# A change to a kernel

A Trainium2 kernel in raw Bass. Each change is traced through the code before it is run; then its result is given, and at the end why.

## The inputs

From the reference program:

~~~python
kernel_name = 'mk_adj_ffn_d2_adj_r2_1c24be'
~~~

The reference program's inputs, by name, type and shape:

~~~text
x: float32 [4096, 128]
adj: float32 [4096, 4096]
L0_gnn_W_in1: float32 [128, 256]
L0_gnn_b_in1: float32 [256]
L0_gnn_W_out1: float32 [256, 256]
L0_gnn_b_out1: float32 [256]
L0_gnn_W_self1: float32 [128, 256]
L0_gnn_b_self1: float32 [256]
L0_gnn_g1: float32 [256]
L0_gnn_be1: float32 [256]
L0_gnn_W_in2: float32 [256, 128]
L0_gnn_b_in2: float32 [128]
L0_gnn_W_out2: float32 [128, 128]
L0_gnn_b_out2: float32 [128]
L0_gnn_W_self2: float32 [256, 128]
L0_gnn_b_self2: float32 [128]
L0_gnn_g2: float32 [128]
L0_gnn_be2: float32 [128]
L0_ffn_gate_w: float32 [128, 8]
L0_ffn_gate_b: float32 [8]
L0_ffn_w1: float32 [8, 128, 512]
L0_ffn_b1: float32 [8, 512]
L0_ffn_w2: float32 [8, 512, 128]
L0_ffn_b2: float32 [8, 128]
L1_gnn_W: float32 [128]
L1_ffn_route_id: int32 [64]
L1_ffn_Wi: float32 [256, 128]
L1_ffn_bi: float32 [256]
L1_ffn_Wr: float32 [2, 16, 256, 256]
L1_ffn_br: float32 [2, 16, 256]
L1_ffn_Ws: float32 [2, 1, 256, 256]
L1_ffn_bs: float32 [2, 1, 256]
L1_ffn_Wo: float32 [128, 256]
L1_ffn_bo: float32 [128]
~~~

## The kernel

This version passes the check below. Parts that the changes do not touch are left out, as marked.

~~~python
from contextlib import ExitStack
import concourse.bass as bass
from concourse import mybir
F32 = mybir.dt.float32
BF16 = mybir.dt.bfloat16
I8 = mybir.dt.int8
I32 = mybir.dt.int32
U32 = mybir.dt.uint32
ALU = mybir.AluOpType
ACT = mybir.ActivationFunctionType
AX = mybir.AxisListType
ds = bass.ds
P = 128
N = 4096
D = 128
DH = 256
NT = N // P
BT = 4
BW = BT * P
NB = N // BW
HT = NT // 2
HALF = HT * BW
QT = NT // 4
QUART = QT * BW
E1 = 8
F1 = 512
FK = F1 // P
CAP = -(-5 * N // (4 * E1))
CT = CAP // P
EPARTS = ((0, 3), (3, CT))
CHUNKS = ((0, 3), (3, 6), (6, 10), (10, 16), (16, 24), (24, 32))
FIRST = 1
XC = 4
XT = NT // XC
ROW = D + 2
E2 = 16
SEG = N // 64
SB = BW // SEG
KH = DH // P
# ... lines 40 to 46 stand in the diff
EPS = 1e-8
LN_EPS = 1e-5
GELU_SCALE = -4096.0
SUM_MAX = 4.0 / 4096.0 / THRESH
EMPTY_SCALE = -1024.0
INF = float("inf")
BIG = 1.0e4
NOWHERE = 1.0e6
CW = 2048
NC = HALF // CW
def build(nc, A, out):
    ctx = ExitStack()
    with ctx:
# ... lines 60 to 63 left out
        def sem(name):
            return ctx.enter_context(nc.semaphore(name))
        thr_d = nc.dram_tensor("thr_d", [NB, BW], F32).ap()
        disp_d = nc.dram_tensor("disp_d", [E1 * CAP, ROW], F32).ap()
        y_d = nc.dram_tensor("y_d", [N, D], F32).ap()
        ring = [[sb(f"ring{s}{h}", [P, HALF]) for h in range(2)] for s in range(2)]
        S = sb("S", [P, NT * D])
        U = sb("U", [P, NT * D])
        R = sb("R", [P, NT * D])
        ident = sb("ident", [P, P])
        ones = sb("ones", [P, P])
        onesb = sb("onesb", [P, P], BF16)
        tri = sb("tri", [P, P], BF16)
# ... lines 77 to 83 left out
        wgate = sb("wgate", [P, E1])
        rb = sb("rb", [P, NT])
        ne = sb("ne", [P, NT])
        neg_half = sb("neg_half", [P, 8])
# ... lines 88 to 93 left out
        ve = small[:, 32:40]
        rstd = small[:, 40:48]
# ... lines 96 to 99 left out
        work = sb("work", [P, WORK])
        def part(at, n):
            return work[:, at:at + n]
        pA, thr, aT = [part(BW * i, BW) for i in range(3)]
        hT = [part(BW * i, BW) for i in (3, 4)]
        own = part(5 * BW, BW)
        z1 = part(6 * BW, BT * DH)
        h1T = part(8 * BW, KH * BW)
        junk = part(10 * BW, CW // 4).bitcast(I8)
        p2T, xb, o2, hnT, msk = [part(BW * i, BW) for i in range(5)]
        thr2 = [part(BW * (5 + i), BW) for i in range(2)]
        rows = part(7 * BW, BT * ROW)
# ... lines 112 to 123 stand in the diff
        at += 16
        rb4 = part(at, 4)
        assert at + 4 <= WORK
# ... lines 127 to 140 stand in the diff
        e_hm = U[:, CAP:(1 + FK) * CAP]
        e_y = [R[:, CAP * i:CAP * (i + 1)] for i in range(2)]
        e_lim, e_sub = [R[:, CAP * (2 + i):CAP * (3 + i)] for i in range(2)]
        e_odd = R[:, CAP * 4:CAP * 5].bitcast(I32)
        e_prob = [R[:, CAP * 5 + 8 * i:CAP * 5 + 8 * i + CT] for i in range(2)]
        w_i = part(at, DH)
        at += DH
        w_s = part(at, L2 * KH * DH)
        at += L2 * KH * DH
        w_o = part(at, KH * D)
        at += KH * D
        b_o = part(at, D)
        at += D
        b_i = part(at, KH)
        b_r = part(at + KH, L2 * KH * E2)
        at += KH + L2 * KH * E2
        b_s = part(at, L2 * KH)
        w_g = part(at + L2 * KH, 1)
        at += L2 * KH + 1
        route_sb = part(at, N // SEG)[0:1].bitcast(I32)
        assert at + N // SEG <= WORK
        F2_INPUTS = [(w_i, "WiT"), (w_s, "WsT"), (w_o, "WoT"), (b_o, "bo_bc"), (b_i, "bi"), (b_r, "br"), (b_s, "bs"),
# ... lines 163 to 169 stand in the diff
        def group_rows(g, m):
            at = m * BW + g * SH % SB * SEG
            return (h_b, h_a)[g * SH // SB][:, at:at + SH * SEG]
        def turned(k, g, pair, m):
            if k == NB:
                return (T, PA)[g % 2][m][:, pair * P:(pair + 1) * P]
            return T[g % 2][:, (pair * KH + m) * P:(pair * KH + m + 1) * P]
        b_last = small[:, 48:48 + L2 * KH * SB].rearrange("p (lm s) -> p lm s", lm=L2 * KH, s=SB)
        last_w = [ring[1][0][:, KH * DH * i:KH * DH * (i + 1)] for i in range(L2 * SB)]
        raw = [U[:, KH * BW + KH * DH * WS + BW * i:KH * BW + KH * DH * WS + BW * (i + 1)] for i in range(2)]
        mv3 = e_rows[0][:, 0:2 * NT]
        rstd3, nm3, ve3 = [e_rows[0][:, NT * i:NT * (i + 1)] for i in range(2, 5)]
        def tiles(ap, n=BT, w=D):
            return ap.rearrange("p (t d) -> p t d", t=n, d=w)
        AW = 2 * BW
        acc = R[:, 0:AW]
        fill = U[:, 0:10 * ROW]
# ... lines 187 to 195 left out
        WEIGHTS = ((t_in1T, "W_in1T"), (t_out1, "W_out1"), (t_in2T, "W_in2T"), (t_out2, "W_out2"),
                   (t_bin1, "b_in1_rep"), (t_bin2, "b_in2_rep"), (t_bs1, "b_self1_bc"), (t_bs2, "b_self2_bc"),
                   (b_all[:, :], "b_out1_bc"), (b_us[:, D:2 * D], "b_out2_bc"), (W_s1[:, :], "W_self1"),
                   (W_us[:, :, D:2 * D], "W_self2"), (gb1[:, :], "gb1"), (wgate[:, :], "gate_w"))
        zeros = U[:, 10 * ROW:10 * ROW + BW]
        FREE = -(-(10 * ROW + BW) // BW)
        NZ = N * D // (P * BW)
        FILLED = 16 * (NZ + 4)
        mv0, rstd0, ve0, st0 = z1[:, 0:2 * NT], z1[:, 2 * NT:3 * NT], z1[:, 3 * NT:4 * NT], z1[:, 4 * NT:10 * NT]
        PA = [pb(f"PA{i}", [P, BW]) for i in range(2)]
        SR = pb("SR", [P, BW])
        SM = pb("SM", [P, BW])
        T = [pb(f"T{i}", [P, BW]) for i in range(2)]
        O = [pb(f"O{i}", [P, BW]) for i in range(2)]
        HB = [PA[0], PA[1], SR, SM]
        LB = [SR, SM, O[0], O[1]]
# ... lines 212 to 215 left out
        s_const = sem("s_const")
# ... lines 217 to 224 left out
        s_ind = sem("s_ind")
# ... lines 226 to 245 left out
        s_ve = sem("s_ve")
# ... lines 247 to 252 left out
        s_thr2 = [sem(f"s_thr2{i}") for i in range(2)]
        s_clean2 = sem("s_clean2")
        s_quart2 = sem("s_quart2")
        s_agg2 = sem("s_agg2")
        s_p2 = sem("s_p2")
        s_t2 = sem("s_t2")
        s_t2u = sem("s_t2u")
        s_mv2 = sem("s_mv2")
# ... lines 261 to 270 stand in the diff
        s_cum = sem("s_cum")
        s_idx = sem("s_idx")
        s_sc = sem("s_sc")
        s_rin = [sem(f"s_rin{i}") for i in range(2)]
        s_ein = [sem(f"s_ein{i}") for i in range(2)]
        s_xTp = sem("s_xTp")
        s_xT = sem("s_xT")
        s_h1 = sem("s_h1")
# ... lines 279 to 284 left out
        s_yin = [sem(f"s_yin{c}") for c in range(len(CHUNKS))]
# ... lines 286 to 295 left out
        s_mv4 = sem("s_mv4")
        s_rstd4 = sem("s_rstd4")
# ... lines 298 to 316 left out
        def load_quarter(eng, M, b, slot, q):
            at = q % 2 * QUART
            eng.dma_start(ring[slot][q // 2][:, at:at + QUART],
                          M[ds(b, 1), :, q * QUART:(q + 1) * QUART].rearrange("o p n -> (o p) n")).then_inc(s_ring[slot][q], 16)
# ... lines 321 to 329 left out
        def alone(eng):
            eng.sem_inc(ticks[eng], 1)
        adjc, adjT = A["adj_cols"], A["adjT_cols"]
        x_t = A["x"].rearrange("(t p) d -> p t d", p=P)
# ... lines 334 to 336 left out
        def store_half(eng, h):
            n = BT // 2
            at = (NB - 1) * BT + h * n
            eng.dma_start(out_t[:, at:at + n, :], tiles(ob[:, h * n * D:(h + 1) * n * D], n)).then_inc(s_last[h], 16)
        block = ctx.enter_context(nc.Block())
        @block.sync
        def _(sp):
            for c in range(XC):
                sp.dma_start(tiles(S[:, c * XT * D:(c + 1) * XT * D], XT), x_t[:, XT * c:XT * (c + 1), :]).then_inc(s_xin[c], 16)
            for q in range(4):
                load_quarter(sp, adjc, blk(0), 0, q)
            for dst, name in WEIGHTS:
                sp.dma_start(dst, A[name]).then_inc(s_wts, 16)
# ... lines 350 to 356 left out
            def empty_buffers(k, q):
# ... lines 358 to 360 left out
                if k == 3:
                    n = E1 * CAP // 4
# ... lines 363 to 381 left out
            def block_inputs(j, slot):
                sp.wait_ge(s_clean2, j - 1)
                alone(sp)
                sp.dma_start(thr2[slot][:, :], thr_d[ds(j, 1), :].to_broadcast([P, BW])).then_inc(s_thr2[slot], 16)
            def load_xb(j):
                sp.wait_ge(s_x1, j + 1)
                alone(sp)
                sp.dma_start(tiles(xb), x_t[:, ds(j * BT, BT), :]).then_inc(s_xb, 16)
            def tail_inputs():
                sp.wait_ge(s_u2u, 2 * NB)
                sp.wait_ge(s_own, NB)
                sp.dma_start(g2, A["g2_bc"]).then_inc(s_wts2, 16)
                sp.dma_start(be2, A["be2_bc"]).then_inc(s_wts2, 16)
                sp.dma_start(gbc, A["gate_b_bc"]).then_inc(s_wts2, 16)
            def refill2(j, slot):
                for n, q in enumerate(ORDER2):
                    if n < 3:
                        sp.wait_ge(s_quart2, (j - 2) * 3 + n + 1)
                    else:
                        sp.wait_ge(s_agg2, j - 1)
# ... lines 402 to 407 left out
                block_inputs(j, slot)
            for j in range(2, NB):
                refill2(j, 1 - j % 2)
            load_xb(NB - 2)
            for n, q in enumerate(ORDER2):
                if n < 3:
                    sp.wait_ge(s_quart2, (NB - 2) * 3 + n + 1)
                else:
# ... lines 416 to 421 stand in the diff
            sp.dma_start(ring[0][1][:, 0:QUART], A["Wr"][1, :, 0:QUART]).then_inc(s_ring[0][2], 16)
            sp.wait_ge(s_sc, 16 * NT)
            def load_expert(e, par):
                if e >= 2:
# ... lines 426 to 435 stand in the diff
            for dst, name in F2_INPUTS:
                sp.dma_start(dst, A[name]).then_inc(s_wts3, 16)
            for e in range(2, E1):
                load_expert(e, e % 2)
            for par in range(2):
                sp.wait_ge(s_sc2[par], 16 * CT * E1 // 2)
            for c, (lo, hi) in enumerate(CHUNKS):
                sp.dma_start(tiles(R[:, lo * D:hi * D], hi - lo), y_t[:, lo:hi, :]).then_inc(s_yin[c], 16)
# ... lines 444 to 458 left out
        def _(act):
            def check(k, q):
# ... lines 461 to 466 left out
                for col in range(q * NC // 2, (q + 1) * NC // 2):
                    src = ring[slot][col // NC][:, col % NC * CW:(col % NC + 1) * CW]
                    act.drain()
                    last = nc.scalar.activation(junk, src, ACT.Gelu, scale=GELU_SCALE, accum_out=csum[slot][:, col:col + 1])
                if q == 3:
                    last.then_inc(s_cnt, 1)
            def empty_cols(k):
# ... lines 474 to 477 left out
                nc.scalar.activation(U[:, cols_of(k)], SR[:, :], ACT.Relu, bias=ones[:, 0:1], scale=EMPTY_SCALE).then_inc(s_ind, 1)
            def evac_hT(k):
                act.wait_ge(s_hTp, k + 1)
                nc.scalar.copy(hT[k % 2], T[0][:, :]).then_inc(s_hT, 1)
            def bias_rows(k):
                if k == 0:
                    act.wait_ge(s_wts, 16 * len(WEIGHTS))
                    act.wait_ge(s_wready, 1)
                    act.wait_ge(s_hn, XC)
# ... lines 487 to 491 left out
            def normalise(k):
                act.wait_ge(s_rstd, k + 1)
                alone(act)
                for t in range(BT):
                    zt = z1[:, t * DH:(t + 1) * DH]
                    last = nc.scalar.activation(zt, zt, ACT.Identity, bias=nm[:, t:t + 1], scale=rstd[:, t:t + 1])
                last.then_inc(s_z, 1)
            def relu_h1(k):
                act.wait_ge(s_zT, k + 1)
                for f in range(KH):
                    last = nc.scalar.activation(h1T[:, f * BW:(f + 1) * BW], T[f][:, :], ACT.Relu,
                                                bias=gb1[:, KH + f:KH + f + 1], scale=gb1[:, f:f + 1])
                last.then_inc(s_h1T, 1)
            act.wait_ge(s_const, 1)
# ... lines 506 to 526 left out
            def step2(k, slot, rnd, prev, nxt):
                if not prev:
                    return
                act.wait_ge(s_agg2, k)
# ... lines 531 to 533 left out
                nc.scalar.copy(hnT, T[1][:, :]).then_inc(s_hn2T, 1)
                act.wait_ge(s_l2, k)
                nc.scalar.activation(ex, lg, ACT.Exp).then_inc(s_ex, 1)
            peeled(act, step2, lambda k: step2(k, 0, 0, True, False))
            def expert(e, par):
                act.wait_ge(s_xTp, e + 1)
                nc.scalar.copy(e_xT[:, 0:BW], T[0][:, :])
                nc.scalar.copy(e_xT[:, BW:CAP], T[1][:, 0:CAP - BW]).then_inc(s_xT, 1)
                for q in range(2 * FK):
                    f, c = q // 2, q % 2
                    act.wait_ge(s_h1, e * (2 * FK) + q + 1)
                    nc.scalar.activation(e_hm[:, f * CAP + c * CAP // 2:f * CAP + (c + 1) * CAP // 2], HB[q % 4][:, 0:CAP // 2],
                                         ACT.Relu, bias=e_b1[par][:, f:f + 1]).then_inc(s_hm, 1)
            for e in range(E1):
                act.wait_ge(s_ein[e % 2], (e // 2 + 1) * 64)
# ... lines 549 to 559 left out
            def step3(k, slot, rnd, prev, nxt):
# ... lines 561 to 570 left out
                nc.scalar.copy(hT3, T[1][:, :]).then_inc(s_hT3, 1)
# ... lines 572 to 575 left out
                if k == NB:
                    for g in range(NG):
                        act.wait_ge(s_la, g + 1)
                        alone(act)
                        rows = group_rows(g, 0)
                        nc.scalar.activation(rows, rows, ACT.Relu).then_inc(s_l, 1)
                    return
                for n in range(L2 * SB):
# ... lines 584 to 589 left out
                    for m in range(KH):
                        src = turned(k, n // SH, s % SH // 2, m)[:, s % 2 * SEG:(s % 2 + 1) * SEG]
# ... lines 592 to 600 left out
        def _(pool):
            nc.gpsimd.memset(ident[:, :], 0.0)
            nc.gpsimd.memset(onesb[:, :], 1.0)
            nc.gpsimd.memset(ones[:, :], 1.0)
            nc.gpsimd.memset(neg_half[:, 0:8], -0.5)
            pool.drain()
            nc.gpsimd.affine_select(out=ident[:, :], in_=ident[:, :], compare_op=ALU.not_equal, fill=1.0, base=0,
                                    pattern=[[-1, P]], channel_multiplier=1)
            nc.gpsimd.affine_select(out=tri[:, :], in_=onesb[:, :], compare_op=ALU.is_ge, fill=0.0, base=0,
                                    pattern=[[1, P]], channel_multiplier=-1).then_inc(s_const, 1)
# ... lines 611 to 613 left out
            nc.gpsimd.memset(tiles(fill, 10, ROW)[:, :, D + 1], NOWHERE).then_inc(s_zero, 1)
            def inv_sqrt(n, var, s_in, at_in, s_out, nth, ve=ve, rstd=rstd):
                pool.wait_ge(s_in, at_in)
                alone(pool)
                nc.gpsimd.tensor_scalar(ve[:, 0:n], var, LN_EPS, 0.0, ALU.add, ALU.add).then_inc(s_ve, 1)
                pool.wait_ge(s_ve, nth)
                alone(pool)
                nc.gpsimd.tensor_tensor(rstd[:, 0:n], ve[:, 0:n], neg_half[:, 0:1].to_broadcast([P, n]), ALU.pow).then_inc(s_out, 1)
            mv8 = tiles(mv[:, :], 8, 2)
            for c in range(XC):
                some = slice(c * XT, (c + 1) * XT)
                inv_sqrt(XT, tiles(mv0, NT, 2)[:, some, 1], s_mv0, c + 1, s_rstd0, c + 1, ve0[:, some], rstd0[:, some])
            def empty_rows(k):
                pool.wait_ge(s_ind, k + 1)
# ... lines 628 to 631 left out
                nc.gpsimd.tensor_tensor(U[:, cols_of(k)], U[:, cols_of(k)], hT[k % 2], ALU.mult).then_inc(s_neh, 1)
            def add_bias(k):
                pool.wait_ge(s_pre0, k + 1)
                alone(pool)
                z4 = tiles(z1, BT, DH)
                nc.gpsimd.tensor_tensor(z4, z4, b_all[:, :].unsqueeze(1).to_broadcast([P, BT, DH]), ALU.add).then_inc(s_pre, 1)
            def moments(k):
                pool.wait_ge(s_mv, k + 1)
                alone(pool)
                nc.gpsimd.tensor_scalar(ve[:, 0:BT], mv8[:, 0:BT, 1], LN_EPS, 0.0, ALU.add, ALU.add).then_inc(s_ve, 1)
                pool.wait_ge(s_ve, XC + k + 1)
                alone(pool)
                nc.gpsimd.tensor_tensor(rstd[:, 0:BT], ve[:, 0:BT], neg_half[:, 0:1].to_broadcast([P, BT]), ALU.pow)
                pool.drain()
                nc.gpsimd.tensor_tensor(nm, nm, rstd[:, 0:BT], ALU.mult).then_inc(s_rstd, 1)
            def own_T2(k):
# ... lines 648 to 650 left out
                nc.gpsimd.tensor_tensor(tiles(own), tiles(U[:, at]), ne[:, blk(k) * BT:(blk(k) + 1) * BT].unsqueeze(2).to_broadcast([P, BT, D]), ALU.mult)
# ... lines 652 to 656 left out
                if k > 0:
                    moments(k - 1)
                else:
                    pool.wait_ge(s_wready, 1)
                add_bias(k)
                if k > 0:
                    own_T2(k - 1)
            moments(NB - 1)
# ... lines 665 to 679 stand in the diff
                    nc.gpsimd.indirect_dma_start(disp_d, bass.IndirectOffsetOnAxis(ap=idx[:, t:t + 1], axis=0),
                                                 rows[:, t * ROW:(t + 1) * ROW], None,
                                                 bounds_check=E1 * CAP - 1, oob_is_err=False).then_inc(s_sc, 16)
            peeled(pool, step2, lambda k: step2(k, 0, 0, True, False))
            for i in range(E1 // 2):
                for par in range(2):
                    for n, (lo, hi) in enumerate(EPARTS):
                        pool.wait_ge(s_y, i * 4 + par * 2 + n + 1)
                        alone(pool)
                        for q in range(lo, hi):
                            nc.gpsimd.indirect_dma_start(y_d, bass.IndirectOffsetOnAxis(ap=e_idx[par][:, q:q + 1], axis=0),
                                                         e_y[par][:, q * D:(q + 1) * D], None,
                                                         bounds_check=N - 1, oob_is_err=False).then_inc(s_sc2[par], 16)
            for c, (lo, hi) in enumerate(CHUNKS):
# ... lines 694 to 700 stand in the diff
                    power.then_inc(s_rstd3, 1)
                else:
                    power.then_inc(s_pow3, 1)
                    pool.wait_ge(s_pow3, c - FIRST + 1)
                    alone(pool)
                    nc.gpsimd.tensor_tensor(nm3[:, lo:hi], nm3[:, lo:hi], rstd3[:, lo:hi], ALU.mult).then_inc(s_rstd3, 1)
# ... lines 707 to 713 stand in the diff
                if k == NB:
                    return
                pool.wait_ge(s_out, k + 1)
                alone(pool)
                nc.gpsimd.dma_start(out_t[:, ds((k - 1) * BT, BT), :], tiles(ob)).then_inc(s_stored, 16)
            peeled(pool, step3, lambda k: step3(k, 0, 0, True, False))
        @block.vector
        def _(dve):
            mv8 = tiles(mv[:, :], 8, 2)
            def stats(tile_of, n):
                for t in range(n):
                    nc.vector.bn_stats(st6[:, 6 * t:6 * t + 6], tile_of(t))
                dve.drain()
                for t in range(n):
                    last = nc.vector.bn_aggr(mv8[:, t, :], st6[:, 6 * t:6 * t + 6])
                return last
# ... lines 730 to 733 left out
            nc.vector.memset(small[:, 20:24], 0.0).then_inc(s_clean2, 2)
            nc.vector.memset(rw_, 0.0).then_inc(s_x1, 1)
            def normalise_x(c):
                dve.wait_ge(s_rstd0, c + 1)
                alone(dve)
                for t in range(c * XT, (c + 1) * XT):
                    tile = S[:, t * D:(t + 1) * D]
                    last = nc.vector.tensor_scalar(tile, tile, mv0[:, 2 * t:2 * t + 1], rstd0[:, t:t + 1], ALU.subtract, ALU.mult)
                last.then_inc(s_hn, 1)
            for c in range(XC):
                dve.wait_ge(s_xin[c], 16)
                alone(dve)
                for t in range(c * XT, (c + 1) * XT):
                    nc.vector.bn_stats(st0[:, 6 * t:6 * t + 6], S[:, t * D:(t + 1) * D])
# ... lines 748 to 753 left out
            normalise_x(XC - 1)
            def reduce_half(dst, slot, h):
                nc.vector.tensor_reduce(dst, ring[slot][h].rearrange("p (t c) -> p c t", t=HT, c=BW), AX.X, ALU.add)
# ... lines 757 to 810 left out
            def masked_sums(k):
                X = U[:, cols_of(k)]
# ... lines 813 to 839 left out
            def mask_if_needed(k):
# ... lines 841 to 846 left out
                with dve.If(flag > 0):
                    dve.wait_ge(s_ind, k + 1)
# ... lines 849 to 877 left out
            def out_tiles(k, some):
                dve.wait_ge(s_pre, k + 1)
                alone(dve)
                for t in some:
# ... lines 882 to 887 left out
                    nc.vector.scalar_tensor_tensor(zt, bank[:, 0:DH], rbp[k % 2][:, t:t + 1], zt, ALU.mult, ALU.add).then_inc(s_o1u, 1)
                dve.drain()
            def moments(k):
                stats(lambda t: z1[:, t * DH:(t + 1) * DH], BT)
                dve.drain()
                nc.vector.tensor_scalar(nm, mv8[:, 0:BT, 0], -1.0, None, ALU.mult).then_inc(s_mv, 1)
            def layer2_inputs(k):
                dve.drain()
                for u in range(2):
                    dve.wait_ge(s_u2, k * 2 + u + 1)
                    alone(dve)
                    src = O[u].rearrange("p (t c) -> p t c", t=2, c=2 * D)
                    cols = slice(blk(k) * BW + u * 2 * D, blk(k) * BW + (u + 1) * 2 * D)
                    nc.vector.tensor_tensor(tiles(U[:, cols], 2), src[:, :, 0:D], b_us[:, 0:D].unsqueeze(1).to_broadcast([P, 2, D]), ALU.add)
                    nc.vector.tensor_tensor(tiles(R[:, cols], 2), src[:, :, D:2 * D], b_us[:, D:2 * D].unsqueeze(1).to_broadcast([P, 2, D]),
                                            ALU.add).then_inc(s_u2u, 1)
            def collect(k):
# ... lines 905 to 908 left out
                nc.vector.tensor_tensor(aT, PA[k % 2][:, :], U[:, cols_of(k)], ALU.add).then_inc(s_aT, 1)
# ... lines 910 to 951 left out
            nc.vector.tensor_copy(W_us[:, :, 0:D], tiles(O[1][:, 0:2 * D], KH))
# ... lines 953 to 958 left out
            layer2_inputs(NB - 1)
            dve.wait_ge(s_own, NB)
            dve.drain()
            def mask2(j, slot, landed):
                for q in range(4):
                    dve.wait_ge(s_ring[slot][q], landed)
                    alone(dve)
                flag = dve.value_load(flags[0:1, ds(j, 1)], min_val=0, max_val=2 * P)
# ... lines 967 to 986 stand in the diff
                nc.vector.tensor_copy(rb4, rb[:, ds(j * BT, BT)])
                dve.wait_ge(s_t2, k + 1)
                alone(dve)
                dve.drain()
                for t in range(BT):
                    c = slice(t * D, (t + 1) * D)
# ... lines 993 to 1003 stand in the diff
                x1 = S[:, ds(j * BW, BW)]
                nc.vector.scalar_tensor_tensor(x1, o2, 0.0, xb, ALU.max, ALU.add).then_inc(s_x1, 1)
                dve.drain()
            def route(k):
                j = k - 1
# ... lines 1009 to 1060 stand in the diff
                alone(dve)
                mask2(k + 1, slot, n_rnd * 16 + 64)
                route(k)
            for k in range(1, NB - 1):
                step2(k, k % 2, (k + 1) // 2)
            for k in (NB - 1, NB):
                add_branch(k)
                route(k)
            dve.wait_ge(s_agg2, NB)
# ... lines 1070 to 1075 left out
            def expert(e, par, rnd):
                er = tiles(e_rows[par], CT, ROW)
                def read(n):
# ... lines 1079 to 1081 left out
                    return nc.vector.tensor_tensor(tiles(e_y[par][:, lo * D:hi * D], hi - lo), tiles(O[n][:, 0:(hi - lo) * D], hi - lo),
                                                   e_b2[par].unsqueeze(1).to_broadcast([P, hi - lo, D]), ALU.add)
                def scale(n):
                    for q in range(*EPARTS[n]):
                        yq = e_y[par][:, q * D:(q + 1) * D]
                        nc.vector.tensor_scalar(yq, yq, e_prob[par][:, q:q + 1], None, ALU.mult)
                    dve.drain()
                def finite(n, between=None):
                    lo, hi = EPARTS[n]
                    y, odd, lim, sub = [v[:, lo * D:hi * D] for v in (e_y[par], e_odd, e_lim, e_sub)]
                    nc.vector.tensor_scalar(odd, y, 0.0, 0.0, ALU.mult, ALU.not_equal)
# ... lines 1093 to 1096 left out
                    nc.vector.scalar_tensor_tensor(sub, y, INF, lim, ALU.is_le, ALU.mult)
# ... lines 1098 to 1102 left out
                if rnd is not None:
                    dve.wait_ge(s_sc2[par], rnd * (16 * CT))
                    alone(dve)
                nc.vector.tensor_copy(e_prob[par], er[:, :, D])
                nc.vector.tensor_copy(e_idx[par], er[:, :, D + 1])
# ... lines 1108 to 1110 left out
                if e < E1 - 1:
# ... lines 1112 to 1117 left out
            for e in range(E1):
                expert(e, e % 2, e // 2 if e >= 2 else None)
            dve.wait_ge(s_wts3, 16 * len(F2_INPUTS))
            for l in range(L2):
                for kk in range(KH):
                    diag = w_s[:, (l * KH + kk) * DH + kk * P:(l * KH + kk) * DH + (kk + 1) * P]
                    nc.vector.tensor_tensor(diag, diag, ident[:, :], ALU.add)
# ... lines 1125 to 1127 left out
            def add_y(c):
                cols = slice(CHUNKS[c][0] * D, CHUNKS[c][1] * D)
                dve.wait_ge(s_yin[c], 16)
                nc.vector.tensor_tensor(R[:, cols], R[:, cols], S[:, cols], ALU.add)
# ... lines 1132 to 1175 left out
            def relu_rows(k, g):
# ... lines 1177 to 1179 left out
                for m in range(KH):
                    src = (T, PA)[g % 2][m][:, 0:SH * SEG]
# ... lines 1182 to 1186 left out
                rows = group_rows(g, KH - 1)
                nc.vector.tensor_scalar(rows, rows, 0.0, None, ALU.max).then_inc(s_lv, 1)
            def step3(k):
                dve.wait_ge(s_oTt, k + 1)
                alone(dve)
                nc.vector.tensor_tensor(x3, T[0][:, :], R[:, ds((k - 1) * BW, BW)], ALU.add).then_inc(s_x3, 1)
                dve.drain()
                stats(lambda t: x3[:, t * D:(t + 1) * D], BT).then_inc(s_mv4, 1)
                for n in (range(2) if k < NB else range(10, 13)):
                    stage_w(k, n)
                dve.wait_ge(s_rstd4, k)
# ... lines 1198 to 1228 left out
                if k < NB:
                    dve.wait_ge(s_fin, k)
                    alone(dve)
                    nc.vector.tensor_tensor(ob, T[0][:, :], x3, ALU.add).then_inc(s_out, 1)
                else:
                    for h in range(2):
# ... lines 1235 to 1237 left out
                        nc.vector.tensor_tensor(ob[:, at], T[h][:, at], x3[:, at], ALU.add).then_inc(s_out, 1)
# ... lines 1239 to 1242 left out
        def _(pe):
            def first_block_tiles():
                pe.wait_ge(s_const, 1)
# ... lines 1246 to 1264 left out
            def raw_sums(k):
                pe.wait_ge(s_part, k + 1)
                if k > 0:
                    pe.wait_ge(s_ind, k)
# ... lines 1269 to 1272 left out
            def sum_verdict(k):
                pe.wait_ge(s_bad, k + 1)
                nc.tensor.matmul(SM[0:1, 2 * BT:2 * BT + 1], bad, ones[:, 0:1], start=True, stop=True).then_inc(s_flag, 1)
            def products(X, slot, lo, hi, s_quarter, order=range(NT), bank=None):
                out_T = PA[slot if bank is None else bank]
                for n in range(lo, hi):
                    t = order[n]
                    mm = nc.tensor.matmul(out_T[:, :], X[:, t * D:(t + 1) * D], ring[slot][t // HT][:, (t % HT) * BW:(t % HT + 1) * BW],
                                          start=n == 0, stop=n == NT - 1)
                    if n % QT == QT - 1 and n < NT - 1:
                        mm.then_inc(s_quarter, 1)
                return mm
# ... lines 1285 to 1295 left out
            def turn_h(k):
                if k >= 2:
                    pe.wait_ge(s_h1T, k - 1)
                for t in range(BT):
                    at = blk(k) * BW + t * P
                    last = nc.tensor.transpose(T[0][:, t * P:(t + 1) * P], S[:, at:at + P], ident[:, :])
                last.then_inc(s_hTp, 1)
            def turn_z(k):
                pe.wait_ge(s_z, k + 1)
                pe.wait_ge(s_hT, min(k + 2, NB))
                for f in range(KH):
                    for t in range(BT):
                        last = nc.tensor.transpose(T[f][:, t * P:(t + 1) * P], z1[:, t * DH + f * P:t * DH + (f + 1) * P], ident[:, :])
# ... lines 1309 to 1331 left out
            def step(k):
# ... lines 1333 to 1336 left out
                for n, piece in L1_PIECES:
                    products(S, k % 2, done, n, s_quart)
                    piece(k)
                    done = n
                products(S, k % 2, done, NT, s_quart).then_inc(s_agg, 1)
            first_block_tiles()
            raw_sums(0)
            sum_verdict(0)
            pe.wait_ge(s_hn, XC)
            for k in range(NB):
                step(k)
            def tail_a(k):
                pe.wait_ge(s_p2, k + 2)
                pe.wait_ge(s_t2u, k)
                for t in range(BT):
# ... lines 1352 to 1360 stand in the diff
                for t in range(BT):
                    last = nc.tensor.matmul(SR[:, t * E1:(t + 1) * E1], hnT[:, t * P:(t + 1) * P], wgate[:, :], start=True, stop=True)
# ... lines 1363 to 1369 stand in the diff
                if not prev:
                    products(U, sl, 0, 4, s_quart2, ROWS2, slot)
                    out_rows(NB - 1, (0, 1))
                    products(U, sl, 4, 9, s_quart2, ROWS2, slot)
                    out_rows(NB - 1, (2, 3))
                    products(U, sl, 9, 18, s_quart2, ROWS2, slot)
# ... lines 1376 to 1381 stand in the diff
                    return
                pe.wait_ge(s_clean2, k + 1)
# ... lines 1384 to 1396 stand in the diff
                tail_c(k)
                tail_d(k)
            peeled(pe, step2, last2)
            def turn_rows(par, rnd):
                pe.wait_ge(s_rin[par], rnd * 16 + 16)
                xr = e_rows[par]
                for q in range(CT):
                    bank, c = (T[0], q) if q < BT else (T[1], 0)
                    last = nc.tensor.transpose(bank[:, c * P:(c + 1) * P], xr[:, q * ROW:q * ROW + D], ident[:, :])
                last.then_inc(s_xTp, 1)
            def expert(e, par, rnd, more):
                pe.wait_ge(s_ein[par], rnd * 64 + 64)
                pe.wait_ge(s_xT, e + 1)
                for q in range(2 * FK):
                    f, c = q // 2, q % 2
                    pe.wait_ge(s_hm, e * (2 * FK) + q + 1)
                    nc.tensor.matmul(HB[q % 4][:, 0:CAP // 2], e_w1[par][:, f * P:(f + 1) * P], e_xT[:, c * CAP // 2:(c + 1) * CAP // 2],
                                     start=True, stop=True).then_inc(s_h1, 1)
                if more:
                    turn_rows(1 - par, rnd + par)
                pe.wait_ge(s_hm, e * (2 * FK) + 2 * FK + 4)
                pe.wait_ge(s_ye, e + 1)
                for bank, (lo, hi) in zip(O, EPARTS):
                    for q in range(lo, hi):
                        c = q - lo
                        for f in range(FK):
                            mm = nc.tensor.matmul(bank[:, c * D:(c + 1) * D], e_hm[:, f * CAP + q * P:f * CAP + (q + 1) * P],
                                                  e_w2[par][:, f * D:(f + 1) * D], start=f == 0, stop=f == FK - 1)
                    mm.then_inc(s_yp, 1)
            pe.wait_ge(s_idx, NB)
            keep_warm(7, S[:, 0:BW], PA[0])
            turn_rows(0, 0)
            for e in range(E1):
                expert(e, e % 2, e // 2, e < E1 - 1)
            pe.wait_ge(s_yin[0], 16)
            keep_warm(3, e_w1[0], PA[0])
            def products3(k, slot, lo, hi):
                for t in range(lo, hi):
                    for c, (first, _) in enumerate(CHUNKS):
# ... lines 1436 to 1442 left out
                    mm = nc.tensor.matmul(PA[slot][:, :], S[:, t * D:(t + 1) * D], ring[1][t // HT][:, (t % HT) * BW:(t % HT + 1) * BW],
                                          start=t == 0, stop=t == NT - 1)
                    if t % QT == QT - 1 and t < NT - 1:
                        mm.then_inc(s_quart3, 1)
                return mm
            def turn_sum(k):
                pe.wait_ge(s_oT, k + 2)
                pe.wait_ge(s_out, k)
                for t in range(BT):
                    last = nc.tensor.transpose(T[0][:, t * P:(t + 1) * P], oT[:, t * P:(t + 1) * P], ident[:, :])
                last.then_inc(s_oTt, 1)
            def turn_hn3(k):
                pe.wait_ge(s_hn3, k)
                for t in range(BT):
                    last = nc.tensor.transpose(T[1][:, t * P:(t + 1) * P], hn3[:, t * P:(t + 1) * P], ident[:, :])
# ... lines 1458 to 1463 left out
            def routed(k, g):
                l, half = g * SH // SB, g % (SB // SH)
                src = (h_a, h_b)[l]
# ... lines 1467 to 1522 left out
def kernel(**inputs):
# ... lines 1524 to 1573 left out
    arrays, A = {}, {}
    for name, a in L.items():
        a = _np.ascontiguousarray(a)
        arrays[f"in_{name}"] = a
        A[name] = nc.dram_tensor(f"in_{name}", a.shape, _mybir.dt.from_np(a.dtype), kind="ExternalInput").ap()
# ... lines 1579 to 1582 left out
~~~

## The check

Each version is built for the chip and then run in the instruction-level simulator with its race detector on. The run must end, and the outputs must be finite and agree with the reference within bounds. A version can fail by a data race, a semaphore race, a deadlock, NaN or inf, wrong values, a read of memory that it has not written, or a refusal by the build. The simulator fills memory that was never written with NaN and refuses most reads of bytes that still belong to an earlier tile.

## Change 1, to the kernel above

~~~diff
--- before.py
+++ after.py
@@ -40,7 +40,7 @@
 L2 = 2
 SH = SB // 2
 NG = L2 * SB // SH
-RAW_AT = (5, 8, 13)
+RAW_AT = (5, 8, 15)
 ORDER2 = (1, 2, 3, 0)
 ROWS2 = [t for q in ORDER2[:3] for t in range(q * QT, (q + 1) * QT)] + list(range(BT, QT)) + list(range(BT))
 THRESH = 1e-6
@@ -112,12 +112,12 @@
         at = 7 * BW + BT * ROW
         g2, be2 = part(at, D), part(at + D, D)
         at += 2 * D
-        lg, ex, sc, cw, w8, cofs, gbc = [part(at + 32 * i, 32) for i in range(7)]
-        at += 224
-        lmax, esum, slot_f, tok = [part(at + 4 * i, 4) for i in range(4)]
-        at += 16
-        off = part(at, 5 * E1)
-        at += 5 * E1
+        lg, ex, sc, cw, w8, ends, gbc, shift = [part(at + 32 * i, 32) for i in range(8)]
+        at += 256
+        lmax, esum, slot_f, tok, over, limit = [part(at + 4 * i, 4) for i in range(6)]
+        at += 24
+        off, placed, gsum = [part(at + E1 * i, E1) for i in range(3)]
+        at += 3 * E1
         idx = part(at, BT).bitcast(U32)
         at += 4
         oh = part(at, 16).bitcast(BF16)
@@ -127,14 +127,14 @@
         at = 0
         e_rows = [part(at + CT * ROW * i, CT * ROW) for i in range(2)]
         at += 2 * CT * ROW
-        e_w1 = [part(at + F1 * i, F1) for i in range(2)]
-        at += 2 * F1
-        e_w2 = [part(at + F1 * i, FK * D) for i in range(2)]
-        at += 2 * FK * D
-        e_b2 = [part(at + D * i, D) for i in range(2)]
-        at += 2 * D
-        e_b1 = [part(at + FK * i, FK) for i in range(2)]
-        at += 2 * FK
+        early = 7 * BW - (F1 + FK * D + D + FK)
+        assert early >= at + F1 + FK * D and early >= 4 * BW
+        e_w1 = [part(early, F1), part(at, F1)]
+        e_w2 = [part(early + F1, FK * D), part(at + F1, FK * D)]
+        at = 7 * BW
+        e_b2 = [part(early + F1 + FK * D, D), part(at, D)]
+        e_b1 = [part(early + F1 + FK * D + D, FK), part(at + D, FK)]
+        at += D + FK
         e_idx = [part(at + 8 * i, CT).bitcast(U32) for i in range(2)]
         at += 16
         e_xT = U[:, 0:CAP]
@@ -163,7 +163,6 @@
                      (w_g, "gnn_W"), (route_sb[:, :], "route")]
         oT, x3, hn3, hT3, ob = [part(BW * i, BW) for i in range(5)]
         h_b = part(5 * BW, KH * BW)
-        assert 7 * BW <= 2 * CT * ROW + 2 * F1 + 2 * FK * D + 2 * D + 2 * FK + 16
         h_a = U[:, 0:KH * BW]
         WS = 4
         wst = [U[:, KH * BW + KH * DH * i:KH * BW + KH * DH * (i + 1)] for i in range(WS)]
@@ -261,10 +260,10 @@
         s_rstd2 = sem("s_rstd2")
         s_xb = sem("s_xb")
         s_x1 = sem("s_x1")
-        s_hn2 = sem("s_hn2")
         s_hn2p = sem("s_hn2p")
         s_hn2T = sem("s_hn2T")
         s_lg = sem("s_lg")
+        s_gsum = sem("s_gsum")
         s_l2 = sem("s_l2")
         s_ex = sem("s_ex")
         s_oh = sem("s_oh")
@@ -416,6 +415,14 @@
                     sp.wait_ge(s_agg2, NB - 1)
                 load_quarter(sp, adjT, 0, 1, q)
             load_xb(NB - 1)
+            def load_weights(e, par):
+                sp.dma_start(e_w1[par], A["w1"][ds(e, 1)].rearrange("o p f -> (o p) f")).then_inc(s_ein[par], 16)
+                sp.dma_start(e_w2[par], A["w2"][ds(e, 1)].rearrange("o p f -> (o p) f")).then_inc(s_ein[par], 16)
+                sp.dma_start(e_b1[par], A["b1"][ds(e, 1)].rearrange("o p f -> (o p) f")).then_inc(s_ein[par], 16)
+                sp.dma_start(e_b2[par], A["b2_bc"][ds(e, 1)].rearrange("o p f -> (o p) f")).then_inc(s_ein[par], 16)
+            sp.wait_ge(s_clean2, NB)
+            alone(sp)
+            load_weights(0, 0)
             sp.wait_ge(s_agg2, NB)
             sp.wait_ge(s_sc, 16 * (NT - BT))
             sp.dma_start(ring[0][0][:, :], A["Wr"][0]).then_inc(s_ring[0][0], 16)
@@ -426,10 +433,8 @@
                     sp.wait_ge(s_ye, e)
                     alone(sp)
                 sp.dma_start(tiles(e_rows[par], CT, ROW), disp_t[:, ds(e * CT, CT), :]).then_inc(s_rin[par], 16)
-                sp.dma_start(e_w1[par], A["w1"][ds(e, 1)].rearrange("o p f -> (o p) f")).then_inc(s_ein[par], 16)
-                sp.dma_start(e_w2[par], A["w2"][ds(e, 1)].rearrange("o p f -> (o p) f")).then_inc(s_ein[par], 16)
-                sp.dma_start(e_b1[par], A["b1"][ds(e, 1)].rearrange("o p f -> (o p) f")).then_inc(s_ein[par], 16)
-                sp.dma_start(e_b2[par], A["b2_bc"][ds(e, 1)].rearrange("o p f -> (o p) f")).then_inc(s_ein[par], 16)
+                if e > 0:
+                    load_weights(e, par)
             load_expert(0, 0)
             load_expert(1, 1)
             sp.dma_start(ring[0][1][:, QUART:HALF], A["Wr"][1, :, QUART:HALF]).then_inc(s_ring[0][3], 16)
@@ -665,15 +670,17 @@
             own_T2(NB - 1)
             pool.wait_ge(s_u2u, 2 * NB)
             nc.gpsimd.iota(w8, pattern=[[0, BT], [-1, E1]], base=E1, channel_multiplier=0, allow_small_or_imprecise_dtypes=True)
-            nc.gpsimd.iota(cofs, pattern=[[0, BT], [CAP, E1]], base=-1, channel_multiplier=0, allow_small_or_imprecise_dtypes=True)
-            nc.gpsimd.iota(tok, pattern=[[P, BT]], base=0, channel_multiplier=1, allow_small_or_imprecise_dtypes=True)
-            nc.gpsimd.memset(off[:, 0:E1], 0.0).then_inc(s_const, 1)
+            nc.gpsimd.iota(ends, pattern=[[0, BT], [CAP, E1]], base=CAP - 1, channel_multiplier=0, allow_small_or_imprecise_dtypes=True)
+            nc.gpsimd.iota(off, pattern=[[CAP, E1]], base=-1, channel_multiplier=0, allow_small_or_imprecise_dtypes=True)
+            nc.gpsimd.iota(tok, pattern=[[P, BT]], base=0, channel_multiplier=1, allow_small_or_imprecise_dtypes=True).then_inc(s_const, 1)
             pool.wait_ge(s_fill, FILLED)
             def step2(k, slot, rnd, prev, nxt):
                 if not prev:
                     return
-                inv_sqrt(BT, mv8[:, 0:BT, 1], s_mv2, k * 2 - 1, s_rstd2, k * 2 + 7 + XC)
-                inv_sqrt(BT, mv8[:, 0:BT, 1], s_mv2, k * 2, s_rstd2, k * 2 + 8 + XC)
+                for nth in (2 * k - 1, 2 * k):
+                    pool.wait_ge(s_mv2, nth)
+                    alone(pool)
+                    nc.gpsimd.tensor_tensor(rstd[:, 0:BT], ve[:, 0:BT], neg_half[:, 0:1].to_broadcast([P, BT]), ALU.pow).then_inc(s_rstd2, 1)
                 pool.wait_ge(s_idx, k)
                 alone(pool)
                 for t in range(BT):
@@ -694,7 +701,7 @@
                 pool.wait_ge(s_mv3, c + 1)
                 alone(pool)
                 nc.gpsimd.tensor_scalar(ve3[:, lo:hi], tiles(mv3, NT, 2)[:, lo:hi, 1], LN_EPS, 0.0, ALU.add, ALU.add).then_inc(s_ve, 1)
-                pool.wait_ge(s_ve, c + 25 + XC)
+                pool.wait_ge(s_ve, c + 9 + XC)
                 alone(pool)
                 power = nc.gpsimd.tensor_tensor(rstd3[:, lo:hi], ve3[:, lo:hi], neg_half[:, 0:1].to_broadcast([P, hi - lo]), ALU.pow)
                 if c < FIRST:
@@ -707,7 +714,7 @@
             def step3(k, slot, rnd, prev, nxt):
                 if not prev:
                     return
-                inv_sqrt(BT, mv8[:, 0:BT, 1], s_mv4, k, s_rstd4, k + 24 + XC + len(CHUNKS))
+                inv_sqrt(BT, mv8[:, 0:BT, 1], s_mv4, k, s_rstd4, k + 8 + XC + len(CHUNKS))
                 pool.wait_ge(s_hn3, k)
                 alone(pool)
                 nc.gpsimd.tensor_tensor(tiles(x3), tiles(x3), b_o.unsqueeze(1).to_broadcast([P, BT, D]), ALU.add).then_inc(s_x3b, 1)
@@ -967,20 +974,19 @@
                 with dve.If(flag > 0):
                     mask_block(slot, thr2[slot], msk)
                 dve.drain().then_inc(s_clean2, 1)
-            def lnorm(k, which, src, dst_of):
-                stats(src, BT).then_inc(s_mv2, 1)
+            def lnorm_stats(src):
+                stats(src, BT)
+                dve.drain()
+                nc.vector.tensor_scalar(ve[:, 0:BT], mv8[:, 0:BT, 1], LN_EPS, None, ALU.add).then_inc(s_mv2, 1)
+            def lnorm_scale(k, which):
                 dve.wait_ge(s_rstd2, k * 2 - 1 + which)
                 alone(dve)
-                for t in range(BT):
-                    last = nc.vector.tensor_scalar(dst_of(t), src(t), mv8[:, t, 0:1], rstd[:, t:t + 1],
-                                                   ALU.subtract, ALU.mult)
-                return last
-            def bc3(ap):
-                return ap.unsqueeze(1).to_broadcast([P, BT, D])
             def e3(ap):
                 return tiles(ap, BT, E1)
             def bce(ap):
                 return ap.unsqueeze(2).to_broadcast([P, BT, E1])
+            def bct(ap):
+                return ap.unsqueeze(1).to_broadcast([P, BT, E1])
             rows3 = tiles(rows, BT, ROW)
             def add_branch(k):
                 j = k - 1
@@ -993,11 +999,14 @@
                     last = nc.vector.scalar_tensor_tensor(o2[:, c], T[0][:, c], rb4[:, t:t + 1], R[:, ds(j * BW + t * D, D)], ALU.mult, ALU.add)
                 last.then_inc(s_t2u, 1)
                 dve.drain()
-                lnorm(k, 0, lambda t: o2[:, t * D:(t + 1) * D], lambda t: o2[:, t * D:(t + 1) * D])
-                dve.drain()
-                nc.vector.tensor_tensor(tiles(o2), tiles(o2), bc3(g2), ALU.mult)
-                dve.drain()
-                nc.vector.tensor_tensor(tiles(o2), tiles(o2), bc3(be2), ALU.add)
+                ot = [o2[:, t * D:(t + 1) * D] for t in range(BT)]
+                lnorm_stats(lambda t: ot[t])
+                for t in range(BT):
+                    nc.vector.scalar_tensor_tensor(ot[t], ot[t], mv8[:, t, 0:1], g2, ALU.subtract, ALU.mult)
+                dve.drain()
+                lnorm_scale(k, 0)
+                for t in range(BT):
+                    nc.vector.scalar_tensor_tensor(ot[t], ot[t], rstd[:, t:t + 1], be2, ALU.mult, ALU.add)
                 dve.drain()
                 dve.wait_ge(s_xb, k * 16)
                 alone(dve)
@@ -1009,52 +1018,63 @@
                 if k > 1:
                     dve.wait_ge(s_sc, (k - 1) * (16 * BT))
                     alone(dve)
-                lnorm(k, 1, lambda t: S[:, ds(j * BW + t * D, D)], lambda t: rows[:, t * ROW:t * ROW + D]).then_inc(s_hn2, 1)
+                x1 = [S[:, ds(j * BW + t * D, D)] for t in range(BT)]
+                lnorm_stats(lambda t: x1[t])
+                nc.vector.tensor_tensor(e3(shift), bct(gsum), bce(mv8[:, 0:BT, 0]), ALU.mult)
+                dve.drain()
+                lnorm_scale(k, 1)
+                nc.vector.tensor_tensor(e3(shift), e3(shift), bce(rstd[:, 0:BT]), ALU.mult)
+                for t in range(BT):
+                    nc.vector.tensor_scalar(rows[:, t * ROW:t * ROW + D], x1[t], mv8[:, t, 0:1], rstd[:, t:t + 1], ALU.subtract, ALU.mult)
+                nc.vector.tensor_tensor(shift, gbc, shift, ALU.subtract)
+                nc.vector.tensor_copy(rows3[:, :, D + 1], tok)
                 dve.wait_ge(s_lg, k)
                 alone(dve)
-                nc.vector.tensor_tensor(lg, SR[:, 0:BT * E1], gbc, ALU.add)
+                nc.vector.tensor_tensor(e3(lg), e3(SR[:, 0:BT * E1]), bce(rstd[:, 0:BT]), ALU.mult)
+                nc.vector.tensor_scalar(tok, tok, float(BW), None, ALU.add)
+                dve.drain()
+                nc.vector.tensor_tensor(lg, lg, shift, ALU.add)
                 dve.drain()
                 nc.vector.tensor_reduce(lmax, e3(lg), AX.X, ALU.max)
                 dve.drain()
+                nc.vector.tensor_tensor(e3(sc), e3(lg), bce(lmax), ALU.is_equal)
+                dve.drain()
+                nc.vector.tensor_tensor(sc, sc, w8, ALU.mult)
                 nc.vector.tensor_tensor(e3(lg), e3(lg), bce(lmax), ALU.subtract).then_inc(s_l2, 1)
+                dve.drain()
+                nc.vector.tensor_reduce(over, e3(sc), AX.X, ALU.max)
+                dve.drain()
+                nc.vector.tensor_tensor(e3(oh), e3(sc), bce(over), ALU.is_equal).then_inc(s_oh, 1)
+                dve.drain()
+                nc.vector.tensor_tensor(cw, ends, oh, ALU.mult)
                 dve.wait_ge(s_ex, k)
                 alone(dve)
                 nc.vector.tensor_reduce(esum, e3(ex), AX.X, ALU.add)
-                nc.vector.tensor_reduce(lmax, e3(ex), AX.X, ALU.max)
-                dve.drain()
-                nc.vector.reciprocal(esum, esum)
-                nc.vector.tensor_tensor(e3(sc), e3(ex), bce(lmax), ALU.is_equal)
-                dve.drain()
-                nc.vector.tensor_tensor(rows3[:, :, D], lmax, esum, ALU.mult)
-                nc.vector.tensor_tensor(sc, sc, w8, ALU.mult)
-                nc.vector.tensor_copy(rows3[:, :, D + 1], tok)
-                dve.drain()
-                nc.vector.tensor_reduce(lmax, e3(sc), AX.X, ALU.max)
-                nc.vector.tensor_scalar(tok, tok, float(BW), None, ALU.add)
-                dve.drain()
-                nc.vector.tensor_tensor(e3(oh), e3(sc), bce(lmax), ALU.is_equal).then_inc(s_oh, 1)
+                dve.drain()
+                nc.vector.tensor_reduce(limit, e3(cw), AX.X, ALU.add)
+                nc.vector.reciprocal(rows3[:, :, D], esum)
+                dve.drain()
                 dve.wait_ge(s_cum, k)
                 alone(dve)
-                for t in range(BT):
-                    nc.vector.tensor_tensor(off[:, (t + 1) * E1:(t + 2) * E1], SM[:, (BT + t) * E1:(BT + t + 1) * E1],
-                                            off[:, t * E1:(t + 1) * E1], ALU.add)
-                    dve.drain()
-                nc.vector.tensor_tensor(cw, SM[:, 0:BT * E1], off[:, 0:BT * E1], ALU.add)
-                dve.drain()
-                nc.vector.tensor_copy(off[:, 0:E1], off[:, BT * E1:(BT + 1) * E1])
-                nc.vector.tensor_scalar(sc, cw, float(CAP), NOWHERE, ALU.is_gt, ALU.mult)
-                nc.vector.tensor_tensor(cw, cw, cofs, ALU.add)
-                dve.drain()
-                nc.vector.tensor_tensor(cw, cw, sc, ALU.add)
+                nc.vector.tensor_tensor(e3(cw), e3(SM[:, 0:BT * E1]), bct(off), ALU.add)
                 dve.drain()
                 nc.vector.tensor_tensor(cw, cw, oh, ALU.mult)
                 dve.drain()
                 nc.vector.tensor_reduce(slot_f, e3(cw), AX.X, ALU.add)
                 dve.drain()
-                nc.vector.tensor_copy(idx, slot_f).then_inc(s_idx, 1)
+                nc.vector.tensor_tensor(over, slot_f, limit, ALU.is_gt)
+                dve.drain()
+                nc.vector.scalar_tensor_tensor(idx, over, NOWHERE, slot_f, ALU.mult, ALU.add).then_inc(s_idx, 1)
+                nc.vector.tensor_reduce(placed, SM[:, BT * E1:2 * BT * E1].rearrange("p (t e) -> p e t", t=BT, e=E1), AX.X, ALU.add)
+                dve.drain()
+                nc.vector.tensor_tensor(off, off, placed, ALU.add)
                 dve.drain()
             dve.wait_ge(s_const, 2)
             dve.wait_ge(s_wts2, 48)
+            dve.wait_ge(s_gsum, 1)
+            alone(dve)
+            nc.vector.tensor_copy(gsum, SR[:, BT * E1:(BT + 1) * E1])
+            dve.drain()
             def step2(k, slot, n_rnd):
                 add_branch(k)
                 dve.wait_ge(s_thr2[slot], n_rnd * 16)
@@ -1352,9 +1372,10 @@
                     last = nc.tensor.transpose(T[0][:, t * P:(t + 1) * P], p2T[:, t * P:(t + 1) * P], ident[:, :])
                 last.then_inc(s_t2, 1)
             def tail_b(k):
-                pe.wait_ge(s_hn2, k)
+                pe.wait_ge(s_x1, k + 1)
                 for t in range(BT):
-                    last = nc.tensor.transpose(T[1][:, t * P:(t + 1) * P], rows[:, t * ROW:t * ROW + D], ident[:, :])
+                    at = (k - 1) * BW + t * P
+                    last = nc.tensor.transpose(T[1][:, t * P:(t + 1) * P], S[:, at:at + P], ident[:, :])
                 last.then_inc(s_hn2p, 1)
             def tail_c(k):
                 pe.wait_ge(s_hn2T, k)
@@ -1363,7 +1384,9 @@
                 last.then_inc(s_lg, 1)
             def tail_d(k):
                 pe.wait_ge(s_oh, k)
-                nc.tensor.matmul(SM[:, 0:BT * E1], tri[:, :], oh, start=True, stop=True)
+                nc.tensor.matmul(SM[:, 0:BT * E1], tri[:, :], oh, start=True, stop=False)
+                for t in range(1, BT):
+                    nc.tensor.matmul(SM[:, t * E1:BT * E1], onesb[:, :], oh[:, 0:(BT - t) * E1], start=False, stop=t == BT - 1)
                 nc.tensor.matmul(SM[:, BT * E1:2 * BT * E1], onesb[:, :], oh, start=True, stop=True).then_inc(s_cum, 1)
             def step2(k, slot, rnd, prev, nxt):
                 sl = 1 - slot
@@ -1376,6 +1399,8 @@
                     turn_z(NB - 1)
                     products(U, sl, 18, 21, s_quart2, ROWS2, slot)
                     layer2_products(NB - 1)
+                    pe.wait_ge(s_ind, NB)
+                    nc.tensor.matmul(SR[:, BT * E1:(BT + 1) * E1], ones[:, :], wgate[:, :], start=True, stop=True).then_inc(s_gsum, 1)
                     products(U, sl, 21, NT - BT, s_quart2, ROWS2, slot)
                     pe.wait_ge(s_u2u, 2 * NB)
                     products(U, sl, NT - BT, NT, s_quart2, ROWS2, slot).then_inc(s_agg2, 1)
@@ -1384,13 +1409,13 @@
                 pe.wait_ge(s_p2, k + 1)
                 products(U, sl, 0, 2, s_quart2, ROWS2, slot)
                 tail_a(k)
-                products(U, sl, 2, 20, s_quart2, ROWS2, slot)
+                products(U, sl, 2, 16, s_quart2, ROWS2, slot)
                 tail_b(k)
-                products(U, sl, 20, 23, s_quart2, ROWS2, slot)
+                products(U, sl, 16, 19, s_quart2, ROWS2, slot)
                 tail_c(k)
-                products(U, sl, 23, 28, s_quart2, ROWS2, slot)
+                products(U, sl, 19, 25, s_quart2, ROWS2, slot)
                 tail_d(k)
-                products(U, sl, 28, NT, s_quart2, ROWS2, slot).then_inc(s_agg2, 1)
+                products(U, sl, 25, NT, s_quart2, ROWS2, slot).then_inc(s_agg2, 1)
             def last2(k):
                 tail_a(k)
                 tail_b(k)
~~~

### Trace

1. Hunks in order.
- RAW_AT's last entry changes from 13 to 15.
- The step-2 scratch in `work` gains `ends`, `shift`, `over`, `limit`, `placed` and `gsum`; `off` shrinks to E1.
- Expert buffers move: parity 0 goes to `early`, parity 1 is split around 7*BW.
- An assert goes.
- `s_hn2` goes and `s_gsum` arrives.
- SP gets `load_weights(0, 0)` after `s_clean2 >= NB`.
- Pool constants change, and of `inv_sqrt` its step 2 does only the power.
- The `s_ve` thresholds drop by 16.
- DVE layer norm and routing are rewritten.
- PE's tail_b reads S, tail_d accumulates offsets in SM, a column-sum matmul writes SR, and the split points move.

2. RAW_AT. Its users are in left-out lines, so only the constant is visible. Nothing printed fails from it.

3. Layout sums, in fp32 columns of `work`. CAP = 640, CT = 5, ROW = 130, BW = 512.
- Step 2: rows 3584..4104, g2/be2 to 4360, the eight 32-wide pieces to 4616, six 4-wide to 4640, `off` 4640..4648, `placed` 4648..4656, `gsum` 4656..4664, idx to 4668, oh to 4684, rb4 to 4688.
- Experts: e_rows 0..1300; early = 3584 - 1156 = 2428; e_w1[1]/e_w2[1] 1300..2324, so both asserts hold. e_b2[1]/e_b1[1] take 3584..3716 and e_idx 3716..3732.
- Then w_i 3732..3988, w_s 3988..5012, w_o to 5268, and the rest ends at 5531.
- `junk` already reaches 10*512 + 512 = 5632, so WORK is at least 5632 and space suffices. h_b ends at 3584, below w_i, so the removed assert still holds in substance.

4. Early weights. Columns 2428..3584 lie on msk (2048..2560) and thr2 (2560..3584). Can a mask still be running? `s_clean2` starts at 2, and mask2 runs for k+1 = 2..7, six increments, each on a `dve.drain()`. The value 8 = NB comes only after the last mask, and the wait asks for NB. The thr2 DMAs were themselves awaited by DVE. No conflict there.

5. Expert counts. load_expert(0) skips its weights since they were sent; s_ein[0] still gets 64 per expert. PE waits for `rnd * 64 + 64`, which is met.

6. Power handshake. DVE writes `ve` and increments s_mv2 at 2k-1 and 2k; Pool waits for the same values and increments s_rstd2; DVE waits for `k * 2 - 1 + which`. For k = 1 these are 1 and 2, and for k = 8 they are 15 and 16. DVE's second `ve` write follows its wait on the first power. Nothing stale is used.

7. s_ve. Former increments are XC + 8 = 12. The chunk c increment makes 13 + c, and the wait is c + 9 + 4. Step 3 has 18 + k against k + 8 + 4 + 6. Both agree.

8. Column sum. The matmul writes SR columns 32..40 after s_ind reaches NB, which covers ACT's read of SR. turn_z(NB-1) before it waits on s_z, which follows DVE's evacuation of the out_rows banks. DVE copies gsum after s_gsum, before add_branch(1); tail_c(1) reaches SR only through s_x1, s_hn2p and s_hn2T. DVE's read is thus ordered before the next write.

9. tail_b. It waits for `s_x1 >= k + 1`; the initial increment is 1, so k = 1 needs the first x1. The columns (k-1)*BW are those written. Logits become rstd*(x·w) + gbc - mean*rstd*sum(w), which matches normalising first.

10. tail_d. The first matmul has start and clears the bank's bits, setting those of columns 0..31. Then t = 1 adds tile i to tile i+1, t = 2 to i+2, t = 3 to i+3. This is the prefix over earlier tiles. The last matmul's start clears bits only, not data, as the Trainium skill's PSUM page states, so columns 0..31 survive.

11. Slots. `off` starts at CAP*e - 1 and cum starts at 1, so the first slot is CAP*e. limit is CAP*(e+1) - 1, and a slot above it gains 1e6, beyond the bounds check. The probability 1/esum is exp(0)/esum. Values agree.

12. End of route. After the change the order is:
`scalar_tensor_tensor(idx, ...).then_inc(s_idx, 1)`
`tensor_reduce(placed, SM[:, BT * E1:2 * BT * E1]..., ALU.add)`
`tensor_tensor(off, off, placed, ALU.add)`
Earlier, `off` was updated before the idx increment. Who relies on s_idx meaning that route is finished? For a middle k, tail_d(k+1) waits on s_oh k+1, which DVE raises after these instructions and their drains. That is ordered.

13. The last trip, k = 8. Pool waits for s_idx >= 8 and issues four scatters; s_sc reaches 16*NT = 512. SP has `sp.wait_ge(s_sc, 16 * NT)`, then load_expert(0), load_expert(1) (no wait for e < 2), a ring DMA, and the F2_INPUTS loop, which has no wait. Its w_s DMA writes columns 3988..5012. DVE's last writes go to `placed` 4648..4656 and `off` 4640..4648, inside w_s. They stand after the increment that begins the chain s_idx → s_sc → SP.

14. Does another semaphore order them? SP's other waits in that stretch are s_clean2 (before route(7) ends), s_agg2 (PE, not dependent on route(8)) and s_sc. `alone(sp)` only increments a tick. The `dve.drain()` after the `off` update raises nothing that SP awaits. So the two DVE writes, and the reads of `off` and `placed`, are unordered with the w_s DMA.

15. The same late instruction reads SM, which is HB[3]. PE waits `s_idx, NB` and later writes HB[3] for expert 0. Its s_hm wait depends on initial increments whose lines are left out, so this one stays undecided.

16. Weighing. Waits balance, so no hang is expected, and space and values close. What remains is the trailing `placed`/`off` pair of route(NB) against the F2 weight load: overlapping bytes in `work` with no semaphore edge. In time the DVE pair would normally be finished first, so values would stay right, but a detector working on ordering should report it. The forecast is a data race.

Verdict before the run: it fails with a data race (chance of passing: 22 in 100).

### Result

The version failed with a data race.

~~~text
RaceCondition: Single-core race (core 0)
READ(work) without proper synchronization with prior op WRITE(work) which is DVE instruction #582, but this READ is only synchronized with DVE instructions through #581.
Prior Instruction I-6591 : DVE TensorTensor out=[dt.float32@work_set+4584:[[5696, 128], [1, 32]]] in=[dt.float32@work_set+4584:[[5696, 128], [1, 32]], dt.float32@small_set+40:[[96, 128], [1, 4], [0, 8]]] op=AluOpType.mult 
Current Instruction I-6596 : DVE TensorTensor out=[dt.float32@work_set+4584:[[5696, 128], [1, 32]]] in=[dt.float32@work_set+4552:[[5696, 128], [1, 32]], dt.float32@work_set+4584:[[5696, 128], [1, 32]]] op=AluOpType.subtract 
~~~

## Trying a fix

Column 4584 of work is `shift`: the eight 32-wide parts start at 4360, and 4552 is `gbc`. In `route`, #582 writes `e3(shift)` times `rstd`. Only four `tensor_scalar` writes to `rows` follow before `tensor_tensor(shift, gbc, shift, ALU.subtract)` reads it. No `dve.drain()` lies between them, so this read is covered only through #581. The change's new `shift` lines set it off. A drain just before the subtraction supplies the missing completion. The change slips in its ordering at the end of `route` too: `placed` and `off` are written after the `s_idx` increment that leads through `s_sc` to the `w_s` load over columns 4640 to 4656. Both belong before that increment, as does the read of SM; the existing drains then cover them.

~~~diff
--- before.py
+++ after.py
@@ -1027,4 +1027,5 @@
                 for t in range(BT):
                     nc.vector.tensor_scalar(rows[:, t * ROW:t * ROW + D], x1[t], mv8[:, t, 0:1], rstd[:, t:t + 1], ALU.subtract, ALU.mult)
+                dve.drain()
                 nc.vector.tensor_tensor(shift, gbc, shift, ALU.subtract)
                 nc.vector.tensor_copy(rows3[:, :, D + 1], tok)
@@ -1058,5 +1059,7 @@
                 alone(dve)
                 nc.vector.tensor_tensor(e3(cw), e3(SM[:, 0:BT * E1]), bct(off), ALU.add)
-                dve.drain()
+                nc.vector.tensor_reduce(placed, SM[:, BT * E1:2 * BT * E1].rearrange("p (t e) -> p e t", t=BT, e=E1), AX.X, ALU.add)
+                dve.drain()
+                nc.vector.tensor_tensor(off, off, placed, ALU.add)
                 nc.vector.tensor_tensor(cw, cw, oh, ALU.mult)
                 dve.drain()
@@ -1066,7 +1069,4 @@
                 dve.drain()
                 nc.vector.scalar_tensor_tensor(idx, over, NOWHERE, slot_f, ALU.mult, ALU.add).then_inc(s_idx, 1)
-                nc.vector.tensor_reduce(placed, SM[:, BT * E1:2 * BT * E1].rearrange("p (t e) -> p e t", t=BT, e=E1), AX.X, ALU.add)
-                dve.drain()
-                nc.vector.tensor_tensor(off, off, placed, ALU.add)
                 dve.drain()
             dve.wait_ge(s_const, 2)
~~~

The new drain completes the scaled `shift` before the subtraction. The moved pair reads SM after `s_cum` and updates `off` only after `cw` has read it, so slots keep their values and the `s_idx` increment now follows every use of SM, `off` and `placed`. No semaphore count or space total changes. The remaining risk is a fault later than the first route, such as the partial accumulation in `tail_d` or the early weights meeting left-out lines. On balance a pass is likelier. Chance of passing: 77 in 100.

The patched version passed the check.

The run bears out the drain as the cure for the named `shift` pair, and no hidden fault followed. It does not show that the moved `placed`/`off` hunk was needed, since no run tested it alone; the code supports it. The patched version was not run on a chip. The new drain also puts the four `rows` writes before the subtraction, and the `off` update now stands before `idx`. The printed lines show no further place to mend.

## Why change 1 failed

The rule, from the message, is that DVE program order alone does not order a read after a write on DVE. Before the change the routing had no `shift`: the gate bias was added straight to the logits, and drains separated the dependent steps after it.

On the chip this pair likely comes out right. The Trainium skill's VectorE page measures stale reads between consecutive DVE ops and says one intervening DVE op removes them; four stand here. That is a measurement, not a guarantee.

The trace in hindsight. The trace forecast a data race, which is what came, but by a wrong cause: it never tests the `shift` pair. Step 9 checks the formula's values but not the ordering between its DVE instructions.

Step 16 is false: "What remains is the trailing `placed`/`off` pair". The unordered write and read of `shift` remain too, and the checker meets them first.

The second fault, of steps 12 to 14, recounts from the code, but no run reported it. The patched version does those updates before the `s_idx` increment.

The SM doubt of step 15 stays unsettled for the failing version. In the patched version that read also comes before the increment that PE awaits. Step 8 leans on left-out lines.

To carry over. To catch a read after a write when DVE arithmetic in raw Bass is reordered, list for every instruction the DVE writes that neither a drain nor an awaited semaphore covers yet, and compare them with its inputs; unrelated DVE ops in between do not satisfy this checker.
